# A change to a kernel

A Trainium2 kernel in raw Bass. Each change is traced through the code before it is run; then its result is given, and at the end why.

## The inputs

The reference program's inputs, by name, type and shape:

~~~text
x: float32 [16, 512, 128]
adj: int32 [16, 512, 512]
L0_gnn_W: float32 [128, 128]
L0_gnn_a_1: float32 [128, 1]
L0_gnn_a_2: float32 [128, 1]
L0_gnn_a_12: float32 [128, 128]
L0_gnn_W_1: float32 [128, 128]
L0_gnn_W_2: float32 [128, 128]
L0_ffn_gate_w: float32 [128, 16]
L0_ffn_gate_b: float32 [16]
L0_ffn_w1: float32 [16, 128, 256]
L0_ffn_b1: float32 [16, 256]
L0_ffn_w2: float32 [16, 256, 128]
L0_ffn_b2: float32 [16, 128]
L0_ffn_gamma: float32 [128]
L0_ffn_beta: float32 [128]
~~~

## The kernel

This version passes the check below. Parts that the changes do not touch are left out, as marked.

~~~python
from contextlib import ExitStack
import concourse.bass as bass
from concourse import mybir
F32 = mybir.dt.float32
BF16 = mybir.dt.bfloat16
I32 = mybir.dt.int32
U32 = mybir.dt.uint32
ALU = mybir.AluOpType
ACT = mybir.ActivationFunctionType
AX_X = mybir.AxisListType.X
P = 128
ALPHA = 0.2
# ... lines 13 to 15 left out
def graph_attention_and_routed_experts(nc, x, adj, W, a_1, a_2, a_12, W_1, W_2, gate_w, gate_b, w1, b1, w2, b2,
                                       gamma, beta, out):
    G, N, D = x.shape
    TPG = N // P
    TILES = G * TPG
    TOK = G * N
    E, _, F = w1.shape
    FC = F // P
    K = 2
    assert D == P and N == 512 and FC == 2 and E == 16
    META = 2
    ROW = D + META
    BIN = TOK + P
    PAD_ROW = E * BIN
# ... lines 30 to 34 left out
    bins = nc.dram_tensor("expert_bins", (PAD_ROW + P, ROW), F32, kind="Internal").ap()
    results = nc.dram_tensor("expert_results", (TOK * K, D), F32, kind="Internal").ap()
    with ExitStack() as ctx:
        def sb(name, shape, dt=F32):
            return ctx.enter_context(nc.sbuf_tensor(name, shape, dt))
        def sem(name):
            return ctx.enter_context(nc.semaphore(name))
        bank = [ctx.enter_context(nc.psum_tensor(f"bank{i}", [P, 512], F32)) for i in range(8)]
        ident = sb("ident", [P, P])
        ident_bf = sb("ident_bf", [P, P], BF16)
        ones_bf = sb("ones_bf", [P, P], BF16)
        before_bf = sb("before_bf", [P, P], BF16)
# ... lines 47 to 58 left out
        M_sb = sb("M_sb", [P, D])
        u1 = sb("u1", [P, 1])
        u2 = sb("u2", [P, 1])
        W21 = sb("W21", [P, 2 * D])
        gate_sb = sb("gate_sb", [P, E])
# ... lines 64 to 71 left out
        x_sb = sb("x_sb", [P, TILES, D])
        xn_all = sb("xn_all", [P, TILES, D])
        token2 = sb("token2", [P, TILES])
        ay4 = sb("ay4", [P, TILES])
        row_min = sb("row_min", [P, TPG])
        row_sum = sb("row_sum", [P, TILES])
        gap = sb("gap", [P, TILES])
        with ExitStack() as graph_only:
            adj_sb = graph_only.enter_context(nc.sbuf_tensor("adj_sb", [P, TPG, N], I32))
            no_edge = graph_only.enter_context(nc.sbuf_tensor("no_edge", [P, TPG, N], BF16))
            prob = graph_only.enter_context(nc.sbuf_tensor("prob", [P, TPG, N], F32))
        yy = sb("yy", [P, 2, TPG, K * D])
        acc = sb("acc", [P, 2, TPG, D])
# ... lines 85 to 93 stand in the diff
        zneg = sb("zneg", [P, TPG, D])
        rinv = sb("rinv", [P, TPG])
        bn = sb("bn", [P, 2 * TPG, 6])
        mv = sb("mv", [P, 2 * TPG, 2])
# ... lines 98 to 105 stand in the diff
        top_no = sb("top_no", [P, TPG, 8], U32)
        chosen = sb("chosen", [P, TPG, K])
        onehot = sb("onehot", [P, TPG * K, E])
        member = sb("member", [P, TPG, E], BF16)
        base = sb("base", [P, E])
        place = sb("place", [P, TPG, E])
        picked = sb("picked", [P, TPG * K, E])
# ... lines 113 to 134 left out
        s_early, s_gnn_w, s_late, s_const = sem("early_loaded"), sem("gnn_weights_loaded"), sem("late_loaded"), sem("constants_made")
        s_wt, s_wt_sb = sem("setup_matmul_done"), sem("setup_copied")
        s_x, s_adj = sem("x_loaded"), sem("adj_loaded")
        s_mask = sem("mask_made")
        s_bn, s_bn1, s_bn2 = sem("first_stats_made"), sem("feat_stats_made"), sem("row_stats_made")
        s_mv1, s_mv2 = sem("feat_variances_made"), sem("row_variances_made")
        s_rs1, s_rs2 = sem("feat_rstd_made"), sem("row_rstd_made")
        s_row_out, s_row_kept, s_slots = sem("row_out_copied"), sem("row_kept"), sem("slot_steps")
        s_pow = [sem("feat_rstd_step"), sem("row_rstd_step")]
        s_feat, s_x2n = sem("feat_made"), sem("rows_made")
        s_ft, s_ft_sb = sem("featT_done"), sem("featT_copied")
        s_qt, s_qt_sb = sem("qT_done"), sem("qT_copied")
        s_small, s_ay, s_logit = sem("ay_done"), sem("ay_copied"), sem("logits_done")
        s_hv, s_hv_sb = sem("vh_done"), sem("vh_copied")
        s_s, s_relu, s_em, s_exp = sem("scores_done"), sem("relu_made"), sem("masked_logits_made"), sem("prob_made")
        s_pt, s_pta, s_ptd = sem("probT_done"), sem("probT_even_copied"), sem("probT_odd_copied")
        s_pv, s_z, s_zneg, s_e = sem("pv_done"), sem("z_made"), sem("zneg_made"), sem("elu_exp_made")
        s_zs = sem("z_steps")
# ... lines 153 to 159 stand in the diff
        s_tx, s_xgt = sem("xgT_done"), sem("xgT_copied")
        s_wc, s_mm1, s_hr = sem("w1_copied"), sem("hidden_done"), sem("hidden_relu_made")
        s_mm2, s_y = sem("expert_out_done"), sem("expert_out_made")
        s_sc = [sem(f"results_scattered_{u}") for u in range(TU)]
        s_gap, s_w = sem("gate_exp_made"), sem("weight_steps")
        s_yy = [sem(f"results_loaded_{u}") for u in range(2)]
        s_fin, s_fmv, s_frs, s_fn, s_fo = sem("final_steps"), sem("final_var"), sem("final_rstd"), sem("final_scaled"), sem("final_made")
        s_out = [sem(f"out_stored_{u}") for u in range(2)]
        s_settled = {name: sem(f"waited_{name}") for name in ("Pool", "DVE")}
        def wait_for(eng, s, value):
            if not isinstance(value, int) or value > 0:
                eng.wait_ge(s, value)
        def settle(eng):
            eng.sem_inc(s_settled[eng.engine.name], 1)
        def tiles_of(array, k):
            return array[:, k * TPG:(k + 1) * TPG] if isinstance(k, int) else array[:, bass.ds(k * TPG, TPG)]
        def tile_at(array, k, i):
            t = k * TPG + i
            return array[:, bass.ds(t, 1)] if not isinstance(t, int) else array[:, t:t + 1]
        class Steps:
            def __init__(self, eng, s, turn, each):
                self.eng, self.s, self.turn, self.each, self.n = eng, s, turn, each, 0
            def did(self, ins):
                ins.then_inc(self.s, 1)
                self.n += 1
            def wait(self):
                self.eng.wait_ge(self.s, self.turn * self.each + self.n)
# ... lines 187 to 198 stand in the diff
        def int_registers(eng, table, at, n, high):
            named[0] += 1
            regs = [eng.alloc_register(f"{table.name}_{named[0]}_{i}") for i in range(n)]
            eng.reg_load(regs, table[0:1, bass.ds(at, n)] if not isinstance(at, int) else table[0:1, at:at + n])
            out = [nc.s_assert_within(eng.snap(r), 0, high, skip_runtime_bounds_check_because="made from counts")
                   for r in regs]
            return out, regs
        def free_registers(eng, regs):
# ... lines 207 to 215 stand in the diff
            x_v = x.rearrange("g (i p) d -> g p i d", p=P)
# ... lines 217 to 234 stand in the diff
            sp.wait_ge(s_tab, 1)
            for e0 in range(0, E, 8):
                at, regs = int_registers(sp, base_i, e0, 8, PAD_ROW)
                for e in range(8):
                    sp.dma_start(bins[bass.ds(at[e], P), :], pad_rows[:, :]).then_inc(s_pad, 16)
# ... lines 240 to 246 stand in the diff
                    t = k * TU + u
                    wait_for(sp, s_tx, t - TU + 1)
                    wait_for(sp, s_y, t - TU + 1)
                    sp.dma_start(xg[:, u, :], bins[bass.ds(at[u], P), :]).then_inc(s_xg[u], 16)
                free_registers(sp, regs)
            loads(0)
            with sp.Fori(1, TURNS) as k:
                loads(k)
            for u in range(TU):
                sp.wait_ge(s_sc[u], 16 * TURNS)
            res_v = results.rearrange("(g i p k) d -> g p i (k d)", g=G, p=P, k=K)
            out_v = out.rearrange("g (i p) d -> g p i d", p=P)
            def load_results(h, b):
                g = h * 2 + b
                wait_for(sp, s_fn, g - 1)
                src = res_v[g] if isinstance(g, int) else res_v[bass.ds(g, 1)].rearrange("a p i d -> p (a i) d")
                sp.dma_start(yy[:, b, :, :], src).then_inc(s_yy[b], 16)
            def store(h, b):
                g = h * 2 + b
                wait_for(sp, s_fo, g + 1)
                dst = out_v[g] if isinstance(g, int) else out_v[bass.ds(g, 1)].rearrange("a p i d -> p (a i) d")
                sp.dma_start(dst, outn[:, b, :, :]).then_inc(s_out[b], 16)
# ... lines 269 to 276 left out
            for b in range(2):
                sp.wait_ge(s_out[b], 16 * (G // 2))
        @block.gpsimd
        def _(pool):
# ... lines 281 to 301 left out
            nc.gpsimd.iota(token2[:, :], [[K * P, TILES]], base=0, channel_multiplier=K,
                           allow_small_or_imprecise_dtypes=True).then_inc(s_const, 1)
            def rstds(o, n, made, done):
                pool.wait_ge(made, n)
                settle(pool)
                nc.gpsimd.tensor_scalar(var_eps[:, o:o + TPG], mv[:, o:o + TPG, 1:2].rearrange("p a b -> p (a b)"), EPS,
                                        None, ALU.add).then_inc(s_pow[o // TPG], 1)
# ... lines 309 to 330 stand in the diff
                    pool.wait_ge(s_y, k * TU + u + 1)
                    settle(pool)
                    nc.gpsimd.indirect_dma_start(results, bass.IndirectOffsetOnAxis(ap=dest[:, u:u + 1], axis=0),
                                                 y[:, u, :], None, bounds_check=TOK * K - 1,
                                                 oob_is_err=False).then_inc(s_sc[u], 16)
            with pool.Fori(0, TURNS) as k:
                scatter_results(k)
            def final_rstd(g):
                pool.wait_ge(s_fmv, g + 1)
                settle(pool)
                nc.gpsimd.tensor_scalar(var_eps[:, 0:TPG], mv[:, 0:TPG, 1:2].rearrange("p a b -> p (a b)"), EPS, None,
                                        ALU.add).then_inc(s_pow[0], 1)
                pool.wait_ge(s_pow[0], g + G + 1)
                nc.gpsimd.tensor_tensor(rstd[:, 0:TPG], var_eps[:, 0:TPG], half[:, 0:TPG], ALU.pow).then_inc(s_frs, 1)
# ... lines 345 to 347 left out
        def _(act):
            def bcast(v, n):
                return v.rearrange("(a n) -> a n", a=1).to_broadcast((P, n))
            for dst, src in ((W_sb[:, :], W), (a12_sb[:, :], a_12), (a1_sb[:, :], a_1), (a2_sb[:, :], a_2),
                             (W21[:, 0:D], W_2), (W21[:, D:2 * D], W_1), (gate_sb[:, :], gate_w),
                             (b1_rows[:, :], b1.rearrange("e (c p) -> (e c) p", p=P)),
                             (gate_bias[:, :], bcast(gate_b, E))):
                act.dma_start(dst, src).then_inc(s_gnn_w, 16)
            act.dma_start(w1_sb[:, :].rearrange("p (e f) -> p e f", e=E), w1.rearrange("e p f -> p e f")).then_inc(s_late, 16)
            act.dma_start(w2_sb[:, :].rearrange("p (a d) -> p a d", d=D),
                          w2.rearrange("e (c p) d -> p (e c) d", p=P)).then_inc(s_late, 16)
            act.dma_start(b2_all[:, :], bcast(b2.rearrange("e d -> (e d)"), E * D)).then_inc(s_late, 16)
# ... lines 360 to 367 stand in the diff
            def relu(k, i):
                act.wait_ge(s_s, k * TPG + i + 1)
                if i == 0:
                    act.wait_ge(s_ay, k + 1)
                nc.scalar.activation(relu4[:, i % 2, :], bank[i % 2][:, :], ACT.Relu, bias=tile_at(ay4, k, i),
                                     scale=4.0).then_inc(s_relu, 1)
            def exps(k, i):
# ... lines 375 to 420 stand in the diff
            nc.scalar.activation(wexp[:, :], gap[:, :], ACT.Exp).then_inc(s_gap, 1)
            def x_copy(t, u):
                act.wait_ge(s_tx, t + 1)
                wait_for(act, s_mm1, t - 1)
                nc.scalar.copy(xgT[:, u % 2, :], bank[u % 2][:, 0:P]).then_inc(s_xgt, 1)
            def ffn(k, last=False):
# ... lines 427 to 446 left out
        def _(pe):
            mm = nc.tensor.matmul
            pe.wait_ge(s_const, 1)
            pe.wait_ge(s_gnn_w, 16 * 9)
            nc.tensor.transpose(bank[0][:, 0:P], W_sb[:, :], ident[:, :])
            nc.tensor.transpose(bank[0][:, P:2 * P], a12_sb[:, :], ident[:, :])
            nc.tensor.transpose(bank[0][:, 2 * P:2 * P + E * FC], b1_rows[:, :], ident[0:E * FC, 0:E * FC]).then_inc(s_wt, 1)
            pe.wait_ge(s_wt_sb, 3)
            mm(bank[1][:, 0:D], a12T[:, :], WT[:, :], start=True, stop=True)
            mm(bank[1][:, D:D + 1], WT[:, :], a1_sb[:, :], start=True, stop=True)
            mm(bank[1][:, D + 1:D + 2], WT[:, :], a2_sb[:, :], start=True, stop=True).then_inc(s_wt, 1)
# ... lines 458 to 539 stand in the diff
            def x_transpose(t, k, u):
                pe.wait_ge(s_xg[u], 16 * (k + 1))
                nc.tensor.transpose(bank[u % 2][:, 0:P], xg[:, u, 0:D], ident[:, :]).then_inc(s_tx, 1)
            def ffn(k, first=False, last=False):
                no, regs = int_registers(pe, expert_i, k * TU, TU + BEFORE, E - 1)
# ... lines 545 to 578 left out
        def _(dve):
# ... lines 580 to 591 left out
            def xt(k, i):
                t = k * TPG + i
                return x_sb[:, t, :] if isinstance(t, int) else x_sb[:, bass.ds(t, 1), :].rearrange("p a d -> p (a d)")
            def xg_of(k):
                return x_sb[:, k * TPG:(k + 1) * TPG, :] if isinstance(k, int) else x_sb[:, bass.ds(k * TPG, TPG), :]
            def mask(k):
                dve.wait_ge(s_adj, 16 * (k + 1))
                wait_for(dve, s_s, k * TPG)
                V.tensor_scalar(no_edge[:, :, :], adj_sb[:, :, :], 0.0, NEG_INF, ALU.is_le, ALU.mult).then_inc(s_mask, 1)
            def stats(k, o, s_stats, s_made):
                settle(dve)
                for i in range(TPG):
                    last = V.bn_stats(bn[:, o + i, :], xt(k, i))
                last.then_inc(s_stats, 1)
                dve.wait_ge(s_stats, k + 1)
                settle(dve)
                for i in range(TPG):
                    last = V.bn_aggr(mv[:, o + i, :], bn[:, o + i, :])
# ... lines 610 to 684 stand in the diff
                s.did(V.tensor_tensor(logit[:, :, :], bank[7][:, E:E + TPG * E].rearrange("p (a e) -> p a e", a=TPG),
                                      gate_bias[:, :].rearrange("p (a e) -> p a e", a=1).to_broadcast((P, TPG, E)), ALU.add))
                s.wait()
                settle(dve)
                for i in range(TPG):
                    last = V.max(top[:, i, :], logit[:, i, :])
                s.did(last)
                s.wait()
                settle(dve)
                for i in range(TPG):
                    V.max_index(top_no[:, i, :], top[:, i, :], logit[:, i, :])
                s.did(V.tensor_tensor(tiles_of(gap, g), top[:, :, 1:2].rearrange("p a b -> p (a b)"),
                                      top[:, :, 0:1].rearrange("p a b -> p (a b)"), ALU.subtract))
                s.wait()
                s.did(V.tensor_copy(chosen[:, :, :], top_no[:, :, 0:K]))
                s.wait()
                V.tensor_copy(row[:, :, D:D + 1].rearrange("p a b -> p (a b)"), tiles_of(token2, g))
                V.tensor_copy(row[:, :, D + 1:D + 2], chosen[:, :, 0:1])
                s.did(V.tensor_tensor(onehot[:, :, :],
                                      expert_no[:, :].rearrange("p (a e) -> p a e", a=1).to_broadcast((P, TPG * K, E)),
                                      chosen[:, :, :].rearrange("p a b -> p (a b)").rearrange("p (a b) -> p a b", b=1).to_broadcast((P, TPG * K, E)),
                                      ALU.is_equal))
                s.wait()
# ... lines 708 to 714 stand in the diff
                                      base[:, :].rearrange("p (a e) -> p a e", a=1).to_broadcast((P, TPG, E)), ALU.add))
                s.wait()
                for j in range(K):
                    V.tensor_tensor(picked[:, :, :].rearrange("p (a k) e -> p a k e", k=K)[:, :, j, :],
                                          onehot[:, :, :].rearrange("p (a k) e -> p a k e", k=K)[:, :, j, :],
# ... lines 720 to 728 stand in the diff
            turns(dve, body)
            tb = Steps(dve, s_tab, 0, 999)
            dve.wait_ge(s_slots, G * SLOT_STEPS)
            tb.did(V.tensor_copy(base_i[:, :], base[:, :]))
            tb.did(V.tensor_tensor(cnt[:, :], base[:, :], bin_start[:, :], ALU.subtract))
            tb.wait()
            tb.did(V.tensor_scalar(cnt_i[:, :], cnt[:, :], float(P - 1), None, ALU.add))
# ... lines 736 to 769 left out
            def out_of(t, u, e, tn):
# ... lines 771 to 775 left out
                V.tensor_tensor(y[:, u, :], bank[6 + u % 2][:, 0:D], b2_all[:, bass.ds(e * D, D)], ALU.add).then_inc(s_y, 1)
            def w1_copy(t, u, e):
                wait_for(dve, s_mm1, t - 3)
                V.tensor_copy(w1_cur[:, u % 4, :], w1_sb[:, bass.ds(e * F, F)]).then_inc(s_wc, 1)
# ... lines 780 to 801 left out
            V.tensor_scalar(wsum[:, :], wexp[:, :], 1.0, None, ALU.add).then_inc(s_w, 1)
            dve.wait_ge(s_w, 1)
            V.reciprocal(wt[:, 0, :], wsum[:, :]).then_inc(s_w, 1)
            dve.wait_ge(s_w, 2)
            V.tensor_tensor(wt[:, 1, :], wexp[:, :], wt[:, 0, :], ALU.mult).then_inc(s_w, 1)
            dve.wait_ge(s_w, 3)
            def final(h, b):
# ... lines 809 to 811 left out
                for j in range(K):
                    if j:
                        s.wait()
                    for i in range(TPG):
# ... lines 816 to 818 left out
                        ins = V.scalar_tensor_tensor(out=acc[:, 0, i, :], in0=yy[:, b, i, j * D:(j + 1) * D], scalar=wc,
                                                     in1=prev, op0=ALU.mult, op1=ALU.add)
                        if j == K - 1 and i == TPG - 1:
                            ins.then_inc(s_fn, 1)
# ... lines 823 to 845 left out
                V.tensor_tensor(outn[:, b, :, :], outn[:, b, :, :], xg_of(g), ALU.add).then_inc(s_fo, 1)
# ... lines 847 to 869 left out
~~~

## The check

Each version is built for the chip and then run in the instruction-level simulator with its race detector on. The run must end, and the outputs must be finite and agree with the reference within bounds. A version can fail by a data race, a semaphore race, a deadlock, NaN or inf, wrong values, a read of memory that it has not written, or a refusal by the build. The simulator fills memory that was never written with NaN and refuses most reads of bytes that still belong to an earlier tile.

## Change 1, to the kernel above

~~~diff
--- before.py
+++ after.py
@@ -85,9 +85,9 @@
         outn = sb("outn", [P, 2, TPG, D])
         fill = sb("fill", [P, 2 * N])
         feat = sb("feat", [P, TPG, D])
-        featT = sb("featT", [P, N])
-        qT = sb("qT", [P, N])
-        vh = sb("vh", [P, TPG, 2 * D])
+        featT = sb("featT", [P, 2, N])
+        qT = sb("qT", [P, 2, N])
+        vh = sb("vh", [P, 2, TPG, 2 * D])
         relu4 = sb("relu4", [P, 2, N])
         probT = sb("probT", [P, 2, N])
         z = sb("z", [P, TPG, D])
@@ -98,8 +98,8 @@
         var_eps = sb("var_eps", [P, 2 * TPG])
         rstd = sb("rstd", [P, 2 * TPG])
         row = sb("row", [P, TPG, ROW])
-        row_out = sb("row_out", [P, TPG, ROW])
-        slots = sb("slots", [P, TPG, K], U32)
+        row_out = sb("row_out", [P, 2, TPG, ROW])
+        slots = sb("slots", [P, 2, TPG, K], U32)
         x2T = sb("x2T", [P, N])
         logit = sb("logit", [P, TPG, E])
         top = sb("top", [P, TPG, 8])
@@ -153,7 +153,7 @@
         s_x2t, s_x2t_sb = sem("x2T_done"), sem("x2T_copied")
         s_gate = sem("gate_steps")
         s_member, s_rank, s_slot = sem("member_made"), sem("rank_done"), sem("slots_made")
-        s_bin = sem("rows_in_bins")
+        s_bin = [sem(f"rows_in_bins_{b}") for b in range(2)]
         s_tab, s_tab_done, s_pad = sem("table_steps"), sem("table_made"), sem("padding_written")
         s_padrow = sem("pad_tile_written")
         s_xg = [sem(f"tokens_loaded_{u}") for u in range(TU)]
@@ -187,12 +187,13 @@
             def end(self):
                 assert self.n == self.each, (self.n, self.each)
         def turns(eng, body):
-            for k in range(3):
-                body(k)
-            with eng.Fori(3, G - 1) as k:
-                body(k)
-            for k in range(G - 1, G + 3):
-                body(k)
+            for k in range(-2, 4):
+                body(k, k % 2, k // 2)
+            with eng.Fori(2, G // 2 - 1) as h:
+                for b in range(2):
+                    body(h * 2 + b, b, h)
+            for k in range(G - 2, G + 3):
+                body(k, k % 2, k // 2)
         def has(k, back):
             return not isinstance(k, int) or 0 <= k - back < G
         named = [0]
@@ -207,9 +208,9 @@
             for r in regs:
                 eng.free_register(r)
         GATE_STEPS, SLOT_STEPS = 5, 2
-        def bin_wait(eng, g):
-            if not isinstance(g, int) or g > 0:
-                eng.wait_ge(s_bin, 16 * K * TPG * g)
+        def bin_wait(eng, b, n):
+            if not isinstance(n, int) or n > 0:
+                eng.wait_ge(s_bin[b], 16 * K * TPG * n)
         block = ctx.enter_context(nc.Block())
         @block.sync
         def _(sp):
@@ -217,18 +218,20 @@
             adj_v = adj.rearrange("g (i p) j -> g p i j", p=P)
             sp.dma_start(x_sb[:, 0:TPG, :], x_v[0]).then_inc(s_x, 16)
             sp.dma_start(adj_sb[:, :, :], adj_v[0]).then_inc(s_adj, 16)
-            sp.wait_ge(s_x, 16)
-            sp.dma_start(x_sb[:, TPG:2 * TPG, :], x_v[1]).then_inc(s_x, 16)
+            for g in range(1, 3):
+                sp.wait_ge(s_x, 16 * g)
+                sp.dma_start(x_sb[:, g * TPG:(g + 1) * TPG, :], x_v[g]).then_inc(s_x, 16)
             def load_adj(g):
                 sp.wait_ge(s_mask, g)
                 src = adj_v[g] if isinstance(g, int) else adj_v[bass.ds(g, 1)].rearrange("a p i j -> p (a i) j")
                 sp.dma_start(adj_sb[:, :, :], src).then_inc(s_adj, 16)
-            with sp.Fori(1, G - 1) as g:
+            with sp.Fori(1, G - 2) as g:
                 load_adj(g)
-                sp.wait_ge(s_x, 16 * g + 16)
-                sp.dma_start(x_sb[:, bass.ds((g + 1) * TPG, TPG), :],
-                             x_v[bass.ds(g + 1, 1)].rearrange("a p i d -> p (a i) d")).then_inc(s_x, 16)
-            load_adj(G - 1)
+                sp.wait_ge(s_x, 16 * g + 32)
+                sp.dma_start(x_sb[:, bass.ds((g + 2) * TPG, TPG), :],
+                             x_v[bass.ds(g + 2, 1)].rearrange("a p i d -> p (a i) d")).then_inc(s_x, 16)
+            for g in range(G - 2, G):
+                load_adj(g)
             sp.wait_ge(s_const, 1)
             sp.dma_start(bins[PAD_ROW:PAD_ROW + P, :], pad_rows[:, :]).then_inc(s_padrow, 16)
             sp.wait_ge(s_padrow, 16)
@@ -240,7 +243,8 @@
                 free_registers(sp, regs)
             sp.wait_ge(s_pad, 16 * E)
             sp.wait_ge(s_tab_done, 1)
-            sp.wait_ge(s_bin, 16 * K * TILES)
+            for b in range(2):
+                bin_wait(sp, b, G // 2)
             def loads(k):
                 at, regs = int_registers(sp, first_row_i, k * TU, TU, PAD_ROW)
                 for u in range(TU):
@@ -309,22 +313,24 @@
                 pool.wait_ge(s_pow[o // TPG], n)
                 nc.gpsimd.tensor_tensor(rstd[:, o:o + TPG], var_eps[:, o:o + TPG], half[:, o:o + TPG],
                                         ALU.pow).then_inc(done, 1)
-            def scatter_rows(g):
-                pool.wait_ge(s_slot, g + 1)
-                pool.wait_ge(s_row_out, g + 1)
-                settle(pool)
-                for i in range(TPG):
+            def scatter_rows(g, b, tiles):
+                if tiles[0] == 0:
+                    pool.wait_ge(s_slot, g + 1)
+                    pool.wait_ge(s_row_out, g + 1)
+                    settle(pool)
+                for i in tiles:
                     for j in range(K):
-                        nc.gpsimd.indirect_dma_start(bins, bass.IndirectOffsetOnAxis(ap=slots[:, i, j:j + 1], axis=0),
-                                                     row_out[:, i, :], None).then_inc(s_bin, 16)
-            def body(k):
-                if has(k, -1):
-                    rstds(0, k + 2, s_mv1, s_rs1)
+                        nc.gpsimd.indirect_dma_start(bins, bass.IndirectOffsetOnAxis(ap=slots[:, b, i, j:j + 1], axis=0),
+                                                     row_out[:, b, i, :], None).then_inc(s_bin[b], 16)
+            def body(k, b, h):
                 if has(k, 3):
-                    scatter_rows(k - 3)
-                if has(k, 1):
-                    rstds(TPG, k, s_mv2, s_rs2)
-            rstds(0, 1, s_mv1, s_rs1)
+                    scatter_rows(k - 3, 1 - b, range(0, TPG // 2))
+                if has(k, 2):
+                    rstds(TPG, k - 1, s_mv2, s_rs2)
+                if has(k, 3):
+                    scatter_rows(k - 3, 1 - b, range(TPG // 2, TPG))
+                if has(k, -2):
+                    rstds(0, k + 3, s_mv1, s_rs1)
             turns(pool, body)
             def scatter_results(k):
                 for u in range(TU):
@@ -360,8 +366,8 @@
             act.dma_start(gamma_all[:, :], bcast(gamma, D)).then_inc(s_late, 16)
             act.dma_start(beta_all[:, :], bcast(beta, D)).then_inc(s_late, 16)
             act.preload_act_table(ACT.Exp)
-            def pt_copy(k, i):
-                n = (k - 1) * TPG + i
+            def pt_copy(g, i):
+                n = g * TPG + i
                 act.wait_ge(s_pt, n + 1)
                 wait_for(act, s_pv, n - 1)
                 nc.scalar.copy(probT[:, 0, :], bank[2][:, :]).then_inc(s_pta, 1)
@@ -375,46 +381,48 @@
                 act.wait_ge(s_em, k * TPG + i + 1)
                 nc.scalar.activation(prob[:, i, :], prob[:, i, :], ACT.Exp, bias=row_min[:, i:i + 1], scale=-1.0,
                                      accum_out=tile_at(row_sum, k, i)).then_inc(s_exp, 1)
-            def body(k):
-                if has(k, 0):
-                    act.wait_ge(s_ft, k + 1)
-                    wait_for(act, s_hv, 2 * k)
-                    nc.scalar.copy(featT[:, :], bank[4][:, :]).then_inc(s_ft_sb, 1)
-                    act.wait_ge(s_qt, k + 1)
-                    wait_for(act, s_s, k * TPG)
-                    nc.scalar.activation(qT[:, :], bank[5][:, :], ACT.Identity, bias=u1[:, :]).then_inc(s_qt_sb, 1)
-                if has(k, 1):
-                    pt_copy(k, 0)
+            def body(k, b, h):
+                if has(k, 1):
+                    pt_copy(k - 1, 0)
                 if has(k, 0):
                     relu(k, 0)
+                if has(k, 2):
+                    act.wait_ge(s_zneg, k - 1)
+                    nc.scalar.activation(zneg[:, :, :], zneg[:, :, :], ACT.Exp).then_inc(s_e, 1)
+                if has(k, 0):
                     relu(k, 1)
                     exps(k, 0)
+                if has(k, 3):
+                    act.wait_ge(s_member, k - 2)
+                    bin_wait(act, 1 - b, h - 2 + b)
+                    nc.scalar.copy(row_out[:, 1 - b, :, :], row[:, :, :]).then_inc(s_row_out, 1)
+                    nc.scalar.copy(tiles_of(xn_all, k - 3), row[:, :, 0:D]).then_inc(s_row_kept, 1)
+                if has(k, 0):
+                    for pair in range(2):
+                        act.wait_ge(s_hv, 2 * k + pair + 1)
+                        if pair == 0:
+                            wait_for(act, s_z, k - 1)
+                        nc.scalar.copy(vh[:, b, 2 * pair:2 * pair + 2, :].rearrange("p a b -> p (a b)"),
+                                       bank[4 + pair][:, :]).then_inc(s_hv_sb, 1)
+                if has(k, 1):
+                    pt_copy(k - 1, 2)
+                if has(k, 0):
+                    relu(k, 2)
+                    exps(k, 1)
+                if has(k, -1):
+                    act.wait_ge(s_ft, k + 2)
+                    nc.scalar.copy(featT[:, 1 - b, :], bank[4][:, :]).then_inc(s_ft_sb, 1)
+                if has(k, 0):
+                    relu(k, 3)
+                    exps(k, 2)
+                if has(k, -1):
+                    act.wait_ge(s_qt, k + 2)
+                    nc.scalar.activation(qT[:, 1 - b, :], bank[5][:, :], ACT.Identity, bias=u1[:, :]).then_inc(s_qt_sb, 1)
                 if has(k, 2):
                     act.wait_ge(s_x2t, k - 1)
                     nc.scalar.copy(x2T[:, :], bank[7][:, :]).then_inc(s_x2t_sb, 1)
-                if has(k, 1):
-                    pt_copy(k, 2)
-                if has(k, 0):
-                    exps(k, 1)
-                    relu(k, 2)
-                    relu(k, 3)
-                    exps(k, 2)
-                if has(k, 2):
-                    act.wait_ge(s_member, k - 1)
-                    bin_wait(act, k - 2)
-                    nc.scalar.copy(row_out[:, :, :], row[:, :, :]).then_inc(s_row_out, 1)
-                    nc.scalar.copy(tiles_of(xn_all, k - 2), row[:, :, 0:D]).then_inc(s_row_kept, 1)
                 if has(k, 0):
                     exps(k, 3)
-                    for pair in range(2):
-                        act.wait_ge(s_hv, 2 * k + pair + 1)
-                        if pair == 0:
-                            wait_for(act, s_z, k)
-                        nc.scalar.copy(vh[:, 2 * pair:2 * pair + 2, :].rearrange("p a b -> p (a b)"),
-                                       bank[4 + pair][:, :]).then_inc(s_hv_sb, 1)
-                if has(k, 1):
-                    act.wait_ge(s_zneg, k)
-                    nc.scalar.activation(zneg[:, :, :], zneg[:, :, :], ACT.Exp).then_inc(s_e, 1)
             act.wait_ge(s_wt_sb, 4)
             turns(act, body)
             act.wait_ge(s_gate, G * GATE_STEPS)
@@ -458,82 +466,96 @@
             pe.wait_ge(s_wt_sb, 6)
             mm(bank[2][:, 0:D], WT[:, :], C_sb[:, :], start=True, stop=True).then_inc(s_wt, 1)
             pe.wait_ge(s_wt_sb, 7)
-            def prob_transposes(k, i):
-                n = (k - 1) * TPG + i
-                pe.wait_ge(s_exp, n + 1)
-                wait_for(pe, s_ptd if i % 2 else s_pta, (k - 1) * 2 + i // 2)
+            def prob_transposes(g, i):
+                pe.wait_ge(s_exp, g * TPG + i + 1)
+                wait_for(pe, s_ptd if i % 2 else s_pta, g * 2 + i // 2)
                 for c in range(TPG):
                     last = nc.tensor.transpose(bank[2 + i % 2][:, c * P:(c + 1) * P], prob[:, i, c * P:(c + 1) * P],
                                                ident[:, :])
                 last.then_inc(s_pt, 1)
-            def scores(k, i):
+            def scores(k, b, i):
                 if i == 0:
                     pe.wait_ge(s_mask, k + 1)
                     pe.wait_ge(s_qt_sb, k + 1)
                 wait_for(pe, s_em, k * TPG + i - 1)
                 mm(bank[i % 2][:, :], ident_bf[:, :], no_edge[:, i, :], start=True, stop=False)
-                mm(bank[i % 2][:, :], qT[:, i * P:(i + 1) * P], featT[:, :], start=False, stop=True).then_inc(s_s, 1)
-            def values(k, i):
+                mm(bank[i % 2][:, :], qT[:, b, i * P:(i + 1) * P], featT[:, b, :], start=False, stop=True).then_inc(s_s, 1)
+            def values(g, b, i):
                 if i == 0:
-                    wait_for(pe, s_z, k - 1)
-                    pe.wait_ge(s_hv_sb, 2 * k)
-                pe.wait_ge(s_ptd if i % 2 else s_pta, (k - 1) * 2 + i // 2 + 1)
+                    wait_for(pe, s_z, g)
+                    pe.wait_ge(s_hv_sb, 2 * g + 2)
+                pe.wait_ge(s_ptd if i % 2 else s_pta, g * 2 + i // 2 + 1)
                 for c in range(TPG):
-                    last = mm(bank[6][:, i * P:(i + 1) * P], probT[:, i % 2, c * P:(c + 1) * P], vh[:, c, 0:D],
+                    last = mm(bank[6][:, i * P:(i + 1) * P], probT[:, i % 2, c * P:(c + 1) * P], vh[:, b, c, 0:D],
                               start=(c == 0), stop=(c == TPG - 1))
                 last.then_inc(s_pv, 1)
-            def body(k):
-                if has(k, 0):
-                    pe.wait_ge(s_feat, k + 1)
-                    wait_for(pe, s_hv_sb, 2 * k - 1)
+            def ranks(g):
+                pe.wait_ge(s_member, g + 1)
+                for a in range(TPG + 1):
+                    o = bank[7][:, E * (a + 1):E * (a + 2)]
+                    for c in range(a):
+                        last = mm(o, ones_bf[:, :], member[:, c, :], start=(c == 0), stop=(a == TPG and c == a - 1))
+                    if a < TPG:
+                        last = mm(o, before_bf[:, :], member[:, a, :], start=(a == 0), stop=True)
+                last.then_inc(s_rank, 1)
+            def body(k, b, h):
+                if has(k, 1):
+                    prob_transposes(k - 1, 0)
+                if has(k, 0):
+                    scores(k, b, 0)
+                if has(k, 3):
+                    ranks(k - 3)
+                if has(k, 1):
+                    prob_transposes(k - 1, 1)
+                if has(k, 0):
+                    scores(k, b, 1)
+                    for i in range(TPG):
+                        last = mm(bank[4 + i // 2][:, (i % 2) * 2 * D:(i % 2 + 1) * 2 * D],
+                                  featT[:, b, i * P:(i + 1) * P], W21[:, :], start=True, stop=True)
+                        if i % 2:
+                            last.then_inc(s_hv, 1)
+                if has(k, 1):
+                    values(k - 1, 1 - b, 0)
+                    prob_transposes(k - 1, 2)
+                if has(k, 0):
+                    scores(k, b, 2)
+                if has(k, 1):
+                    values(k - 1, 1 - b, 1)
+                if has(k, -1):
+                    pe.wait_ge(s_feat, k + 2)
+                    wait_for(pe, s_hv_sb, 2 * k + 1)
                     for i in range(TPG):
                         last = nc.tensor.transpose(bank[4][:, i * P:(i + 1) * P], feat[:, i, :], ident[:, :])
                     last.then_inc(s_ft, 1)
-                if has(k, 3):
-                    pe.wait_ge(s_member, k - 2)
-                    for a in range(TPG + 1):
-                        o = bank[7][:, E * (a + 1):E * (a + 2)]
-                        for c in range(a):
-                            last = mm(o, ones_bf[:, :], member[:, c, :], start=(c == 0), stop=(a == TPG and c == a - 1))
-                        if a < TPG:
-                            last = mm(o, before_bf[:, :], member[:, a, :], start=(a == 0), stop=True)
-                    last.then_inc(s_rank, 1)
-                if has(k, 0):
-                    pe.wait_ge(s_ft_sb, k + 1)
-                    wait_for(pe, s_hv_sb, 2 * k)
-                    mm(bank[5][:, :], M_sb[:, :], featT[:, :], start=True, stop=True).then_inc(s_qt, 1)
-                    wait_for(pe, s_member, k - 2)
+                if has(k, 1):
+                    prob_transposes(k - 1, 3)
+                if has(k, 0):
+                    scores(k, b, 3)
+                if has(k, 1):
+                    values(k - 1, 1 - b, 2)
+                if has(k, -1):
+                    pe.wait_ge(s_ft_sb, k + 2)
+                    wait_for(pe, s_hv_sb, 2 * k + 2)
+                    mm(bank[5][:, :], M_sb[:, :], featT[:, 1 - b, :], start=True, stop=True).then_inc(s_qt, 1)
                     wait_for(pe, s_slot, k - 2)
-                    wait_for(pe, s_ay, k)
+                    wait_for(pe, s_ay, k + 1)
                     for i in range(TPG):
-                        last = mm(bank[7][:, i:i + 1], featT[:, i * P:(i + 1) * P], u2[:, :], start=True, stop=True)
+                        last = mm(bank[7][:, i:i + 1], featT[:, 1 - b, i * P:(i + 1) * P], u2[:, :], start=True, stop=True)
                     last.then_inc(s_small, 1)
-                for i in range(TPG):
-                    if has(k, 1):
-                        prob_transposes(k, i)
-                    if has(k, 0):
-                        scores(k, i)
-                    if i == 2 and has(k, 2):
-                        pe.wait_ge(s_x2t_sb, k - 1)
-                        for c in range(TPG):
-                            last = mm(bank[7][:, E * (c + 1):E * (c + 2)], x2T[:, c * P:(c + 1) * P], gate_sb[:, :],
-                                      start=True, stop=True)
-                        last.then_inc(s_logit, 1)
-                    if has(k, 1):
-                        values(k, i)
-                    if i == 1 and has(k, 2):
-                        pe.wait_ge(s_x2n, k - 1)
-                        pe.wait_ge(s_ay, min(k + 1, G) if isinstance(k, int) else k + 1)
-                        wait_for(pe, s_slot, k - 2)
-                        for c in range(TPG):
-                            last = nc.tensor.transpose(bank[7][:, c * P:(c + 1) * P], row[:, c, 0:D], ident[:, :])
-                        last.then_inc(s_x2t, 1)
-                if has(k, 0):
-                    for i in range(TPG):
-                        last = mm(bank[4 + i // 2][:, (i % 2) * 2 * D:(i % 2 + 1) * 2 * D], featT[:, i * P:(i + 1) * P],
-                                  W21[:, :], start=True, stop=True)
-                        if i % 2:
-                            last.then_inc(s_hv, 1)
+                if has(k, 1):
+                    values(k - 1, 1 - b, 3)
+                if has(k, 2):
+                    pe.wait_ge(s_x2n, k - 1)
+                    pe.wait_ge(s_ay, min(k + 2, G) if isinstance(k, int) else k + 2)
+                    wait_for(pe, s_slot, k - 2)
+                    for c in range(TPG):
+                        last = nc.tensor.transpose(bank[7][:, c * P:(c + 1) * P], row[:, c, 0:D], ident[:, :])
+                    last.then_inc(s_x2t, 1)
+                    pe.wait_ge(s_x2t_sb, k - 1)
+                    for c in range(TPG):
+                        last = mm(bank[7][:, E * (c + 1):E * (c + 2)], x2T[:, c * P:(c + 1) * P], gate_sb[:, :],
+                                  start=True, stop=True)
+                    last.then_inc(s_logit, 1)
             turns(pe, body)
             pe.wait_ge(s_late, 16 * 5)
             pe.wait_ge(s_tab_done, 1)
@@ -610,75 +632,77 @@
                 last.then_inc(s_made, 1)
             V.memset(mv[:, :, :], 1.0).then_inc(s_bn, 1)
             dve.wait_ge(s_bn, 1)
-            dve.wait_ge(s_x, 16)
-            stats(0, 0, s_bn1, s_mv1)
-            mask(0)
-            dve.wait_ge(s_rs1, 1)
-            for i in range(TPG):
-                ins = V.tensor_scalar(feat[:, i, :], xt(0, i), mv[:, i, 0:1], rstd[:, i:i + 1], ALU.subtract, ALU.mult)
-            ins.then_inc(s_feat, 1)
-            def body(k):
-                if has(k, 3):
-                    slot(k - 3)
-                if has(k, 0):
-                    dve.wait_ge(s_small, k + 1)
-                    V.tensor_scalar(tiles_of(ay4, k), bank[7][:, 0:TPG], 4.0, None, ALU.mult).then_inc(s_ay, 1)
-                for i in range(TPG):
-                    if has(k, 0):
-                        dve.wait_ge(s_relu, k * TPG + i + 1)
-                        wait_for(dve, s_pt, (k - 1) * TPG + i + 1)
-                        settle(dve)
-                        V.tensor_tensor_reduce(prob[:, i, :], bank[i % 2][:, :], relu4[:, i % 2, :], -ALPHA, 3e38,
-                                               ALU.add, ALU.min, row_min[:, i:i + 1]).then_inc(s_em, 1)
-                    if has(k, 1) and i % 2 == 0:
-                        n = (k - 1) * TPG + i + 1
-                        dve.wait_ge(s_pt, n + 1)
-                        wait_for(dve, s_pv, n - 1)
-                        V.tensor_copy(probT[:, 1, :], bank[3][:, :]).then_inc(s_ptd, 1)
-                    if i == 0 and has(k, -1):
-                        dve.wait_ge(s_x, 16 * (k + 2))
-                        stats(k + 1, 0, s_bn1, s_mv1)
-                    if i == 2 and has(k, -1):
-                        dve.wait_ge(s_rs1, k + 2)
-                        dve.wait_ge(s_ft, k + 1)
-                        for c in range(TPG):
-                            last = V.tensor_scalar(feat[:, c, :], xt(k + 1, c), mv[:, c, 0:1], rstd[:, c:c + 1],
-                                                   ALU.subtract, ALU.mult)
-                        last.then_inc(s_feat, 1)
-                    if i == 2 and has(k, 2):
-                        gate(k - 2)
-                if has(k, 1):
-                    zs = Steps(dve, s_zs, k - 1, 3)
-                    dve.wait_ge(s_exp, k * TPG)
-                    zs.did(V.reciprocal(rinv[:, :], tiles_of(row_sum, k - 1)))
+            def scores(k, i):
+                if has(k, 0):
+                    dve.wait_ge(s_relu, k * TPG + i + 1)
+                    wait_for(dve, s_pt, (k - 1) * TPG + i + 1)
+                    settle(dve)
+                    V.tensor_tensor_reduce(prob[:, i, :], bank[i % 2][:, :], relu4[:, i % 2, :], -ALPHA, 3e38,
+                                           ALU.add, ALU.min, row_min[:, i:i + 1]).then_inc(s_em, 1)
+            def pt_copy(g, i):
+                n = g * TPG + i
+                dve.wait_ge(s_pt, n + 1)
+                wait_for(dve, s_pv, n - 1)
+                V.tensor_copy(probT[:, 1, :], bank[3][:, :]).then_inc(s_ptd, 1)
+            def body(k, b, h):
+                if has(k, 2):
+                    g = k - 2
+                    zs = Steps(dve, s_zs, g, 3)
+                    dve.wait_ge(s_pv, (g + 1) * TPG)
+                    zs.did(V.reciprocal(rinv[:, :], tiles_of(row_sum, g)))
                     zs.wait()
-                    dve.wait_ge(s_pv, k * TPG)
                     for i in range(TPG):
                         last = V.scalar_tensor_tensor(out=z[:, i, :], in0=bank[6][:, i * P:(i + 1) * P],
-                                                      scalar=rinv[:, i:i + 1], in1=vh[:, i, D:2 * D], op0=ALU.mult,
+                                                      scalar=rinv[:, i:i + 1], in1=vh[:, b, i, D:2 * D], op0=ALU.mult,
                                                       op1=ALU.add)
                     last.then_inc(s_z, 1)
-                    dve.wait_ge(s_z, k)
+                    dve.wait_ge(s_z, g + 1)
                     V.tensor_scalar(zneg[:, :, :], z[:, :, :], 0.0, None, ALU.min).then_inc(s_zneg, 1)
-                    zs.did(V.scalar_tensor_tensor(out=z[:, :, :], in0=z[:, :, :], scalar=0.0, in1=xg_of(k - 1),
+                scores(k, 0)
+                if has(k, 2):
+                    zs.did(V.scalar_tensor_tensor(out=z[:, :, :], in0=z[:, :, :], scalar=0.0, in1=xg_of(g),
                                                   op0=ALU.max, op1=ALU.add))
-                if has(k, -1):
-                    mask(k + 1)
-                if has(k, 1):
-                    dve.wait_ge(s_e, k)
+                if has(k, 3):
+                    slot(k - 3, 1 - b, h - 2 + b)
+                scores(k, 1)
+                if has(k, 1):
+                    pt_copy(k - 1, 1)
+                if has(k, 2):
+                    dve.wait_ge(s_e, g + 1)
                     zs.wait()
-                    zs.did(V.scalar_tensor_tensor(out=xg_of(k - 1), in0=zneg[:, :, :], scalar=-1.0, in1=z[:, :, :],
+                    zs.did(V.scalar_tensor_tensor(out=xg_of(g), in0=zneg[:, :, :], scalar=-1.0, in1=z[:, :, :],
                                                   op0=ALU.add, op1=ALU.add))
                     zs.wait()
                     zs.end()
-                    stats(k - 1, TPG, s_bn2, s_mv2)
-                    dve.wait_ge(s_rs2, k)
-                    wait_for(dve, s_row_out, k - 1)
-                    wait_for(dve, s_row_kept, k - 1)
+                    stats(g, TPG, s_bn2, s_mv2)
+                scores(k, 2)
+                if has(k, -2):
+                    dve.wait_ge(s_x, 16 * (k + 3))
+                    stats(k + 2, 0, s_bn1, s_mv1)
+                if has(k, 2):
+                    dve.wait_ge(s_rs2, g + 1)
+                    wait_for(dve, s_row_out, g)
+                    wait_for(dve, s_row_kept, g)
                     for i in range(TPG):
-                        last = V.tensor_scalar(row[:, i, 0:D], xt(k - 1, i), mv[:, TPG + i, 0:1],
+                        last = V.tensor_scalar(row[:, i, 0:D], xt(g, i), mv[:, TPG + i, 0:1],
                                                rstd[:, TPG + i:TPG + i + 1], ALU.subtract, ALU.mult)
                     last.then_inc(s_x2n, 1)
+                scores(k, 3)
+                if has(k, 1):
+                    pt_copy(k - 1, 3)
+                if has(k, -1):
+                    dve.wait_ge(s_small, k + 2)
+                    V.tensor_scalar(tiles_of(ay4, k + 1), bank[7][:, 0:TPG], 4.0, None, ALU.mult).then_inc(s_ay, 1)
+                    mask(k + 1)
+                if has(k, -2):
+                    dve.wait_ge(s_rs1, k + 3)
+                    wait_for(dve, s_ft, k + 2)
+                    for c in range(TPG):
+                        last = V.tensor_scalar(feat[:, c, :], xt(k + 2, c), mv[:, c, 0:1], rstd[:, c:c + 1],
+                                               ALU.subtract, ALU.mult)
+                    last.then_inc(s_feat, 1)
+                if has(k, 2):
+                    gate(k - 2)
             def gate(g):
                 s = Steps(dve, s_gate, g, GATE_STEPS)
                 dve.wait_ge(s_logit, g + 1)
@@ -708,7 +732,7 @@
                 oh = onehot[:, :, :].rearrange("p (a k) e -> p a k e", k=K)
                 V.tensor_tensor(member[:, :, :], oh[:, :, 0, :], oh[:, :, 1, :], ALU.add).then_inc(s_member, 1)
                 s.end()
-            def slot(g):
+            def slot(g, b, before):
                 s = Steps(dve, s_slots, g, SLOT_STEPS)
                 dve.wait_ge(s_rank, g + 1)
                 s.did(V.tensor_tensor(place[:, :, :], bank[7][:, E:(TPG + 1) * E].rearrange("p (a e) -> p a e", a=TPG),
@@ -720,9 +744,9 @@
                                           place[:, :, :], ALU.mult)
                 s.did(V.tensor_tensor(base[:, :], base[:, :], bank[7][:, (TPG + 1) * E:(TPG + 2) * E], ALU.add))
                 s.wait()
-                bin_wait(dve, g)
+                bin_wait(dve, b, before)
                 with nc.allow_low_precision(reason="summed in float32; row numbers are whole"):
-                    V.tensor_reduce(slots[:, :, :].rearrange("p a k -> p (a k)"), picked[:, :, :], AX_X,
+                    V.tensor_reduce(slots[:, b, :, :].rearrange("p a k -> p (a k)"), picked[:, :, :], AX_X,
                                     ALU.add).then_inc(s_slot, 1)
                 s.end()
             dve.wait_ge(s_const, 1)
~~~

### Trace

**1. Hunks in order.**
- `featT`, `qT`, `vh`, `row_out` and `slots` gain a parity axis of 2.
- `s_bin` becomes two semaphores.
- `turns` runs k from -2, loops over h in pairs, and passes `(k, b, h)`.
- `bin_wait` takes a parity and a count.
- SP loads x two groups ahead and drains both `s_bin`.
- Pool splits the scatter in halves around `rstds(TPG, …)`. `rstds(0, …)` runs two groups ahead.
- ACT, PE and DVE bodies are reordered. z moves to k-2, ranks and slots stay at k-3, ft/qT/small move to k+1, and feat moves to k+2.

**2. Trip counts.** The prologue covers k=-2..3, `Fori(2, G // 2 - 1)` covers 4..G-3, and the tail covers G-2..G+2, so each k runs once for even G. In the loop `has` is always true. At k=G-3, k+2=G-1, and at k=4, k-3=1, so both bounds are legal. In Python -1 % 2 is 1, so k=-1 writes `featT[:, 1 - b]` = slot 0, which group 0 reads with b=0.

**3. Space and shapes.** Growth is 2048 (featT) + 2048 (qT) + 4096 (vh) + 2080 (row_out) + 32 (slots) = 10304 bytes per partition. The unseen tensors prevent a total, so this remains a small residual. `slots[:, b, i, j:j + 1]` is [P,1] and `row_out[:, b, i, :]` is [P,ROW], the same forms as before.

**4. x and adj loads.** x0, x1 and x2 each follow a full wait on the last. In trip g, `sp.wait_ge(s_x, 16 * g + 32)` means x0..x(g+1) have landed, then x(g+2) is loaded; g=G-3 loads G-1. DVE body k waits `16 * (k + 3)` for x(k+2). SP trip k first needs `s_mask` at k, made by `mask(k-1)` in DVE body k-2. No cycle arises here.

**5. featT, qT and banks 4, 5.** Could ACT overwrite `featT[:, 1 - b]` in body k while PE still reads group k-1? ACT waits `s_ft` at k+2. PE issues that transpose after scores and vh of k-1, and the Trainium skill says matmuls start and complete in program order. The same holds for qT through `s_qt`.

Bank 4 takes ft(k+1) after `s_hv_sb` reaches 2k+1. Bank 5 takes qt(k+1) after 2k+2. The vh matmuls of k follow `s_ft_sb` k+1 (waited in body k-1) and `s_qt_sb` k+1 (waited in `scores(k, b, 0)`). Both banks are closed by semaphores.

**6. vh and bank 6.** ACT writes `vh[:, b]` for group k. The old contents belong to k-2, which values(k-2) and z(k-2) read. `wait_for(act, s_z, k - 1)` covers z(k-2), itself behind `s_pv` 4(k-1).
PE values(k-1,0) writes bank 6 after `s_z` at k-1, so z(k-2) has been read. At k=1 g is 0, no wait is needed, and bank 6 has had no graph reader. z reads parity b for k-2, which matches.

The direct `s_exp` wait before `row_sum` is removed. The new `s_pv` wait follows prob_transposes, each of which waited `s_exp`, so the order survives transitively.

**7. Banks 0 to 3.** scores(k,0) waits `s_em` 4k-1, the count after scores(k-1,2); scores(k,1) waits 4k. DVE overwrites `prob[:, i]` only after `s_pt` 4(k-1)+i+1. For probT half 1, pt_copy(g,1) waits `s_pv` 4g, after values(g-1,3); pt_copy(g,3) waits 4g+2, after values(g,1). The ACT half waits 4g-1 and 4g+1, after values(g-1,2) and values(g,0). All agree.

**8. Bank 7, the most shared bank.** PE order in body k is ranks(k-3), small(k+1), x2t(k-2), logits(k-2).
- ranks(k-3) waits `s_member` k-2, so gate(k-3) has read the logits, and DVE read ay(k) before that gate.
- small(k+1) waits `s_slot` k-2, so slot(k-3) has read the ranks and totals. The dropped `s_member` wait is implied.
- x2t(k-2) waits `s_ay` k+2, so ay(k+1) is read. For k=G-1 and later `min(k + 2, G)` stops at G, the number of ay steps.
- logits wait `s_x2t_sb` k-1.

Each start=True finds no open accumulation group in the bank.

**9. Row, slots and bins.** For k=2h+b, g=k-3 has parity 1-b. With b=0, g=2(h-2)+1 has h-2 odd predecessors; with b=1, g=2(h-1) has h-1. Thus `h - 2 + b` is exact: k=3 gives 0, k=4 gives 0, k=5 gives 1, k=G+2 gives G/2-1.

Could two groups mix in one `s_bin[b]`? Scatter g follows slot g, which waited for all 128 increments of each earlier same-parity group. A full count therefore means full landing, as the Trainium skill requires of DMA semaphores.

DVE rewrites `row` for k-2 after `s_row_out` and `s_row_kept` reach k-2. PE's read of row(k-3) precedes its logits, hence gate(k-3). The later half of the scatter keeps the earlier Pool waits on slots and row_out.

**10. Statistics.** stats(k+2,0) rewrites `mv[0:TPG]` after body k-1 waited `s_rs1` k+2 and used the old values. feat(k+2) waits `s_ft` k+2, so PE has read feat(k+1). `s_pow[0]` gets G graph increments, matching `g + G + 1` in `final_rstd`. `zs` has three counted steps and `each` is 3.

**11. Deadlock over body k.**
- DVE's opening z needs values(k-2,3), in PE body k-1.
- PE reaches scores(k,1) and vh on counts from body k-1, and ranks on gate(k-3).
- ACT's relus 0 and 1 and the zneg Exp need those plus DVE's z; row_out also stands behind exps(k, 0), which waits for DVE's scores(k,0).
- DVE then does scores(k,0), slot, scores(k,1), pt_copy 1.
- ACT copies vh and probT 2, relu 2 runs, and featT follows PE's ft(k+1), whose feat came from DVE body k-1.
- PE does scores 3; ACT does relu 3; DVE does scores 3 and pt_copy 3; PE does qt and small; DVE does ay.
- x2t also needs `s_x2n`. Its row write waits Pool's `rstds(TPG, k - 1)`, behind only slot, row_out and `s_mv2`.
- ACT copies x2T, PE does logits, and DVE's gate ends the body. feat(k+2) needs Pool's last `rstds`, behind stats(k+2).

At k=-1 only ft, qt, small, ay and mask for group 0 run, beside stats and feat for 1. In the tail, G+1 runs the last logits and gate, and G+2 the last ranks, slot and scatter. Every wait points backwards.

**12. Weighing.** No fault emerged. The riskiest access is small(k+1) entering bank 7 between ranks and logits; `wait_for(pe, s_slot, k - 2)` and the `s_ay` wait before x2t close it. What remains is the unformed space total and the unseen lines. The forecast is a pass.

Verdict before the run: it passes the check (chance of passing: 84 in 100).

### Result

The version passed the check.

## Why change 1 passed

A near version failed with a semaphore race:

~~~text
SemaphoreRace: Activation (I-1151) waits for semaphore $150 rows_in_bins >= 128, which can be met by Pool (I-489) (incremented it to 16), Pool (I-492) (incremented it to 32), Pool (I-495) (incremented it to 48), Pool (I-498) (incremented it to 64), Pool (I-506) (incremented it to 80), Pool (I-509) (incremented it to 96), Pool (I-512) (incremented it to 112), Pool (I-515) (incremented it to 128) and also by Pool (I-535) (incremented it to 144), Pool (I-538) (incremented it to 160), Pool (I-541) (incremented it to 176), Pool (I-544) (incremented it to 192), Pool (I-554) (incremented it to 208), Pool (I-557) (incremented it to 224), Pool (I-560) (incremented it to 240), Pool (I-563) (incremente [cut]
~~~

From that version to this one (the hunks that bear on the fault; 4 others are left out):

~~~diff
--- before.py
+++ after.py
@@ -154,5 +154,5 @@
         s_gate = sem("gate_steps")
         s_member, s_rank, s_slot = sem("member_made"), sem("rank_done"), sem("slots_made")
-        s_bin = sem("rows_in_bins")
+        s_bin = [sem(f"rows_in_bins_{b}") for b in range(2)]
         s_tab, s_tab_done, s_pad = sem("table_steps"), sem("table_made"), sem("padding_written")
         s_padrow = sem("pad_tile_written")
@@ -189,10 +189,10 @@
         def turns(eng, body):
             for k in range(-2, 4):
-                body(k, k % 2)
+                body(k, k % 2, k // 2)
             with eng.Fori(2, G // 2 - 1) as h:
                 for b in range(2):
-                    body(h * 2 + b, b)
+                    body(h * 2 + b, b, h)
             for k in range(G - 2, G + 3):
-                body(k, k % 2)
+                body(k, k % 2, k // 2)
         def has(k, back):
             return not isinstance(k, int) or 0 <= k - back < G
@@ -209,7 +209,7 @@
                 eng.free_register(r)
         GATE_STEPS, SLOT_STEPS = 5, 2
-        def bin_wait(eng, g):
-            if not isinstance(g, int) or g > 1:
-                eng.wait_ge(s_bin, 16 * K * TPG * (g - 1))
+        def bin_wait(eng, b, n):
+            if not isinstance(n, int) or n > 0:
+                eng.wait_ge(s_bin[b], 16 * K * TPG * n)
         block = ctx.enter_context(nc.Block())
         @block.sync
@@ -321,6 +322,6 @@
                     for j in range(K):
                         nc.gpsimd.indirect_dma_start(bins, bass.IndirectOffsetOnAxis(ap=slots[:, b, i, j:j + 1], axis=0),
-                                                     row_out[:, b, i, :], None).then_inc(s_bin, 16)
-            def body(k, b):
+                                                     row_out[:, b, i, :], None).then_inc(s_bin[b], 16)
+            def body(k, b, h):
                 if has(k, 3):
                     scatter_rows(k - 3, 1 - b, range(0, TPG // 2))
@@ -394,5 +395,5 @@
                 if has(k, 3):
                     act.wait_ge(s_member, k - 2)
-                    bin_wait(act, k - 3)
+                    bin_wait(act, 1 - b, h - 2 + b)
                     nc.scalar.copy(row_out[:, 1 - b, :, :], row[:, :, :]).then_inc(s_row_out, 1)
                     nc.scalar.copy(tiles_of(xn_all, k - 3), row[:, :, 0:D]).then_inc(s_row_kept, 1)
@@ -663,5 +664,5 @@
                                                   op0=ALU.max, op1=ALU.add))
                 if has(k, 3):
-                    slot(k - 3, 1 - b)
+                    slot(k - 3, 1 - b, h - 2 + b)
                 scores(k, 1)
                 if has(k, 1):
@@ -732,5 +733,5 @@
                 V.tensor_tensor(member[:, :, :], oh[:, :, 0, :], oh[:, :, 1, :], ALU.add).then_inc(s_member, 1)
                 s.end()
-            def slot(g, b):
+            def slot(g, b, before):
                 s = Steps(dve, s_slots, g, SLOT_STEPS)
                 dve.wait_ge(s_rank, g + 1)
@@ -744,5 +745,5 @@
                 s.did(V.tensor_tensor(base[:, :], base[:, :], bank[7][:, (TPG + 1) * E:(TPG + 2) * E], ALU.add))
                 s.wait()
-                bin_wait(dve, g)
+                bin_wait(dve, b, before)
                 with nc.allow_low_precision(reason="summed in float32; row numbers are whole"):
                     V.tensor_reduce(slots[:, b, :, :].rearrange("p a k -> p (a k)"), picked[:, :, :], AX_X,
~~~

The easiest place to break is the reuse of `row_out` and `slots`, each now two deep. The near version counted every scatter on one `s_bin` and waited for `16 * K * TPG * (g - 1)`. For the third group that is 128, the eight increments of the first group. Its message shows an Activation wait for 128 that Pool's first eight DMAs can meet, yet increments to 144 and beyond from later DMAs can meet it too. Those likely belong to the second group, which uses the other slot and need not have finished. The skill page on DMA states the rule: completions of DMAs sharing a semaphore can fill each other's count.

Here `.then_inc(s_bin[b], 16)` counts each parity alone, and `bin_wait(act, 1 - b, h - 2 + b)` asks for exactly that parity's earlier groups: 0 at k=3 and k=4, 1 at k=5. The next scatter on that semaphore waits `s_row_out` and `s_slot` at g + 1, which come after ACT's and DVE's own waits. So nothing later can raise the count while either engine waits, and the full value means the old rows have been read and written.

On a chip. No chip run of this version is shown, and a pass in the simulator leaves that open.

The trace in hindsight. The forecast was right. Step 9 decided it: the parity counts recount correctly, and the slot wait precedes the next scatter. It argues through `s_slot` only, and that also covers ACT's own wait, the one in the near message, since slot g has waited for the increments which that wait counts; `pool.wait_ge(s_row_out, g + 1)` closes it a second way.

Step 2 is false in "each k runs once for even G": at G = 4 the prologue's range holds k=2 and 3 and the tail's, starting at G-2=2, holds them too, so it does not hold for every even G. Here G is 16, by the printed shape of x, and each k runs once.

Step 3's unformed space total is settled by the pass.

To carry over. When a buffer that DMAs read becomes two deep and a wait counts only part of the completions that may be in flight, check that each slot's completions have their own semaphore or are ordered after the other slot's, and that the next DMA on it cannot be issued before every wait on the old count has passed or the increments which that wait counts have all arrived.
